# A change to a kernel

A Trainium2 kernel in raw Bass. Each change is traced through the code before it is run; then its result is given, and at the end why.

## The inputs

From the reference program:

~~~python
kernel_name = 'mk_seq_postln_d1_jaxref_r4_6d01df'
~~~

The reference program's inputs, by name, type and shape:

~~~text
L0_attn_x: float32 [16, 512, 256]
L0_attn_Wq: float32 [256, 256]
L0_attn_bq: float32 [256]
L0_attn_Wk: float32 [256, 256]
L0_attn_bk: float32 [256]
L0_attn_Wv: float32 [256, 256]
L0_attn_bv: float32 [256]
L0_attn_Wo: float32 [256, 256]
L0_attn_bo: float32 [256]
L0_ffn_wqkv: float32 [2, 256, 1536]
L0_ffn_q_scale: float32 [2, 64]
L0_ffn_k_scale: float32 [2, 64]
L0_ffn_wo: float32 [2, 512, 256]
L0_ffn_ln_g: float32 [2, 256]
L0_ffn_ln_b: float32 [2, 256]
L0_ffn_w1: float32 [2, 256, 1364]
L0_ffn_b1: float32 [2, 1364]
L0_ffn_w2: float32 [2, 682, 256]
L0_ffn_b2: float32 [2, 256]
~~~

## The kernel

This version passes the check below. Parts that the changes do not touch are left out, as marked.

~~~python
from contextlib import ExitStack
import numpy as np
import concourse.bass as bass
from concourse import mybir
F32 = mybir.dt.float32
F32R = mybir.dt.float32r
BF16 = mybir.dt.bfloat16
ACT = mybir.ActivationFunctionType
ALU = mybir.AluOpType
AX = mybir.AxisListType
P = 128
SEQS, SEQ, CH = 16, 512, 256
TILES = SEQ // P
CT = CH // P
HEADS, HDIM = 16, 16
JH = HEADS // CT
UNITS = TILES * TILES
# ... lines 18 to 24 left out
def exists(n):
    return not isinstance(n, int) or 0 <= n < SEQS
def less_at_of(ready_at, u):
    return [(i, 1) for i in range(4) if u == ready_at[i] + 2] + [(i, 0) for i in range(4) if u == ready_at[i] + 1]
def head_attention(nc, ctx, x_in, w, x_out, consts, W0=None, raw=None):
    ident, identr, half = consts["ident"], consts["identr"], consts["minus_half"]
    minus_identb = consts["minus_identb"]
    def sb(name, shape, dtype=F32):
        return ctx.enter_context(nc.sbuf_tensor("a_" + name, shape, dtype))
    def sem(name):
        return ctx.enter_context(nc.semaphore("a_" + name))
    def bank(name, shape=(P, 512)):
        return ctx.enter_context(nc.psum_tensor("a_" + name, list(shape), F32))
    wq, wk, wv, wo = (sb(n, [P, CT, CH]) for n in ("wq", "wk", "wv", "wo"))
    bq, bk = (sb(n, [P, CT]) for n in ("bq", "bk"))
    OUT, VALUE = 0, 1
    b_row, b_rest = sb("b_row", [1, 2, CH]), sb("b_rest", [1, 2, 2, CH])
    b_terms, b_rows = sb("b_terms", [1, 3, 2, CH], BF16), sb("b_rows", [3, 2, CH], BF16)
    ones_b = sb("ones_b", [3, P], BF16)
    x_tok = sb("x", [P, TILES, CH])
    x_res = [sb(f"xr{i}", [P, CH]) for i in range(2)]
    xT = sb("xT", [P, CT, SEQ])
    parts = [sb(f"parts{i}", [P, 3, CT, SEQ], BF16) for i in range(2)]
    qk8 = [[sb(f"{n}8{i}", [P, JH, CT, SEQ], BF16) for n in "qk"] for i in range(2)]
    v_pad = [sb(f"v{i}", [P, TILES, HEADS // 2, 64]) for i in range(2)]
    NE = 4
    probs = [sb(f"p{i}", [P, HEADS, P]) for i in range(NE)]
# ... lines 52 to 58 stand in the diff
    stats, carrier, mv = sb("stats", [P, 6]), sb("carrier", [P, 1]), [sb(f"mv{i}", [P, 2]) for i in range(2)]
# ... lines 60 to 67 stand in the diff
    B = [bank("B0"), bank("B1")]
    s_w = sem("weights_loaded")
    s_w0 = sem("next_weights_loaded")
    s_x = sem("x_loaded")
# ... lines 72 to 77 left out
    s_part = sem("part")
# ... lines 79 to 82 left out
    s_hm = sem("half_max")
    s_nm = sem("negmax")
# ... lines 85 to 88 left out
    s_lz = sem("ln_z")
# ... lines 90 to 96 left out
    s_r = sem("resid")
# ... lines 98 to 122 left out
        last = [(i, 2) for i in range(4) if u == READY_AT[i] + 2]
# ... lines 124 to 132 left out
    def _(sp):
# ... lines 134 to 147 left out
        for dst, name in ((wq, "Wq"), (wk, "Wk"), (wv, "Wv"), (wo, "Wo")):
            sp.dma_start(dst[:], w[name].rearrange("(k p) o -> p k o", p=P)).then_inc(s_w, 16)
        sp.dma_start(bq[:], w["bq"]).then_inc(s_w, 16)
        sp.dma_start(bk[:], w["bk"]).then_inc(s_w, 16)
        sp.dma_start(b_row[:, OUT], w["bo"].unsqueeze(0)).then_inc(s_w, 16)
        sp.dma_start(b_row[:, VALUE], w["bv"].unsqueeze(0)).then_inc(s_w, 16)
# ... lines 154 to 180 left out
        for i in range(2):
            sp.wait_ge(s_out[i], 16 * SEQS * TILES // 2)
        if W0 is not None:
            sp.wait_ge(s_w0, 16 * (LAYER_LOADS + 1))
    @block.gpsimd
    def _(pool):
# ... lines 187 to 195 left out
        def normalise(n, u):
            e = probs[u % NE][:, DVE_HEADS:]
            pool.wait_ge(s_zi, UNITS * n + u + 1)
            nc.gpsimd.tensor_tensor(e, e, zinv[u % 2][:].unsqueeze(1).to_broadcast([P, HEADS - DVE_HEADS, P]),
                                    ALU.mult).then_inc(s_pp, 1)
        def rstd_of(n, qt):
# ... lines 202 to 204 left out
            nc.gpsimd.tensor_tensor(rstd[qt % 2][:], vareps[qt % 2][:], half[:, 0:1], ALU.pow).then_inc(s_rs, 1)
# ... lines 206 to 220 left out
    def _(act):
# ... lines 222 to 233 left out
        def part_of_qk(n, i, part):
# ... lines 235 to 239 left out
            nc.scalar.activation(parts[which][:, part, ot], B[ot][:], ACT.Identity,
                                 bias=(bq, bk)[which][:, ot:ot + 1]).then_inc(s_part, 1)
        def ln_of_z(n, u):
# ... lines 243 to 245 left out
            nc.scalar.activation(ln_z[:], Z, ACT.Ln, scale=1.0 / Z_SCALE).then_inc(s_lz, 1)
            act.wait_ge(s_lz, U + 1)
            need(act, s_pp, U - 1)
            nc.scalar.activation(zinv[u % 2][:], ln_z[:], ACT.Exp, scale=-1.0).then_inc(s_zi, 1)
        def zinv_to_psum(n, u):
            U = UNITS * n + u
            need(act, s_av, U)
            nc.scalar.activation(ZI, ln_z[:], ACT.Exp, scale=-1.0).then_inc(s_zp, 1)
# ... lines 254 to 256 left out
        for i, part in ORDER:
# ... lines 258 to 261 left out
        def normalise_rows(nn, qt):
# ... lines 263 to 265 left out
            nc.scalar.activation(normed[qt % 2][:], resid[qt % 2][:], ACT.Identity, bias=shift[qt % 2][:, 0:1],
                                 scale=rstd[qt % 2][:, 0:1]).then_inc(s_n, 1)
        def one(n, par, r):
            for u in units_of(n):
                if exists(n):
                    U = UNITS * n + u
                    need(act, s_av, U - NE + 1)
                    for b in range(4):
                        hs = slice(4 * b, 4 * b + 4)
                        act.wait_ge(s_sub, 4 * U + b + 1)
                        nc.scalar.activation(probs[u % NE][:, hs], S[:, hs], ACT.Exp, scale=HDIM ** -0.5).then_inc(s_exp, 1)
# ... lines 277 to 285 left out
                if uu % TILES == TILES - 1 and exists(nn):
                    qt = uu // TILES
                    act.wait_ge(s_av, UNITS * nn + uu + 1)
                    need(act, s_Y, TILES * nn + qt - 1)
                    nc.scalar.activation(oT[qt % 2][:], O[:, 0:CT], ACT.Copy, scale=1.0 / Z_SCALE).then_inc(s_oT, 1)
# ... lines 291 to 302 left out
    def _(dve):
# ... lines 304 to 311 left out
        def one(n, par, r):
            for u in units_of(n):
                if exists(n):
                    U = UNITS * n + u
                    dve.wait_ge(s_S, 2 * U + 1)
# ... lines 317 to 327 stand in the diff
                if residual_now:
                    qt = ur // TILES
                    dve.wait_ge(s_Y, TILES * nr + qt + 1)
                    dve.wait_ge(s_xr[qt % 2], 16 * (2 * nr + qt // 2 + 1))
                    need(dve, s_n, TILES * nr + qt - 1)
                    nc.vector.tensor_tensor(resid[qt % 2][:], Y, x_res[qt % 2][:], ALU.add).then_inc(s_r, 1)
                if exists(nn):
                    dve.wait_ge(s_zp, UNITS * nn + uu + 1)
                    e = probs[uu % NE][:, :DVE_HEADS]
                    nc.vector.tensor_tensor(e, e, ZI.unsqueeze(1).to_broadcast([P, DVE_HEADS, P]),
                                            ALU.mult).then_inc(s_p, 1)
                nn, back, uu = lagged(n, u, 8, UNITS)
                if uu % TILES == TILES - 1 and exists(nn):
# ... lines 341 to 344 left out
                    nc.vector.tensor_scalar(shift[qt % 2][:], mv[qt % 2][:, 0:1], rstd[qt % 2][:, 0:1], -1.0,
                                            ALU.mult, ALU.mult).then_inc(s_sh, 1)
                nn, back, uu = lagged(n, u, 7, UNITS)
                if uu % TILES == TILES - 1 and exists(nn):
# ... lines 349 to 354 left out
                    nc.vector.tensor_scalar(vareps[qt % 2][:], mv[qt % 2][:, 1:2], EPS, None, ALU.add).then_inc(s_st, 1)
                nn, back, uu = lagged(n, u, 6, UNITS)
                if uu % TILES == TILES - 1 and exists(nn):
                    m = TILES * nn + uu // TILES
                    dve.wait_ge(s_r, m + 1)
# ... lines 360 to 362 left out
    def _(pe):
# ... lines 364 to 386 left out
        def less_part(n, i, part):
            which, ot = divmod(i, CT)
            pe.wait_ge(s_part, part_count(n, i, part))
            nc.tensor.matmul(B[ot][:], minus_identb[:], parts[which][:, part, ot], start=False, stop=True,
                             skip_group_check=True).then_inc(s_less, 1)
        def project_v(n, tile, k):
            j, t = divmod(tile, 2)
            if t == 0 and k == 0:
                piece_free(n, 6 + j)
                nc.tensor.matmul(B[j][:].rearrange("p (t c) -> p t c", t=2), ones_b[:],
                                 b_rows[:, VALUE].unsqueeze(1).to_broadcast([3, 2, CH]), start=True, stop=False,
                                 skip_group_check=True)
# ... lines 399 to 402 left out
        def output(n, uu):
# ... lines 404 to 407 left out
            for k in range(CT):
                last = nc.tensor.matmul(Y, oT[qt % 2][:, k], wo[:, k], start=False, stop=(k == CT - 1),
                                        skip_group_check=True)
# ... lines 411 to 425 left out
        def less_max(U, u):
            pe.wait_ge(s_nm, U + 1)
            for b in range(4):
                nc.tensor.matmul(S[:, 4 * b:4 * b + 4], identr[:],
                                 negmax[u % 2][:].unsqueeze(1).to_broadcast([P, 4, P]),
                                 start=False, stop=True, skip_group_check=True).then_inc(s_sub, 1)
        def times_v(nn, uu, pn, part):
            qt, kt = uu // TILES, uu % TILES
            t, e = divmod(part, 2)
            if part == 0:
                if kt == 0:
                    need(pe, s_oT, TILES * nn + qt)
                pe.wait_ge(s_p, UNITS * nn + uu + 1)
                if uu == 0:
                    pe.wait_ge(s_vv, 2 * nn + 2)
            if part == 2 * (DVE_HEADS // JH):
                pe.wait_ge(s_pp, UNITS * nn + uu + 1)
            for g in range(4):
                last = nc.tensor.matmul(
# ... lines 445 to 447 left out
                    skip_group_check=True)
            if part == 3:
                last.then_inc(s_av, 1)
        def sum_z(nn, uu, pair):
# ... lines 452 to 455 left out
            for j in (2 * pair, 2 * pair + 1):
                last = nc.tensor.matmul(Z, ident[:], z4[uu % 4][:, j], start=(j == 0), stop=(j == 3),
                                        skip_group_check=True)
# ... lines 459 to 475 left out
        def one(n, par, r):
            for u in units_of(n):
                ahead = exists(n) and exists(n + 1)
                if exists(n):
                    less_max(UNITS * n + u, u)
# ... lines 481 to 488 stand in the diff
                    if exists(n) and u < UNITS - 1:
                        scores_bank(n, par, r, u + 1, b)
                    elif ahead:
# ... lines 492 to 496 left out
                nn, back, uu = lagged(n, u, 3, UNITS)
                if exists(nn):
                    for part in range(4):
                        times_v(nn, uu, par if not back else 1 - par, part)
                for i, part in lesses:
                    if part == 0:
                        less_part(n + 1, i, part)
# ... lines 504 to 510 stand in the diff
                        pe.wait_ge(s_x, 16 * (n + 2))
                        transpose_x(n + 1)
                    for i in range(4):
# ... lines 514 to 521 left out
def make_constants(nc, ctx):
    def sb(name, shape, dtype=F32):
        return ctx.enter_context(nc.sbuf_tensor("c_" + name, shape, dtype))
    c = {"ident": sb("ident", [P, P]), "identr": sb("identr", [P, P], F32R),
         "identb": sb("identb", [P, P], BF16), "minus_identb": sb("minus_identb", [P, P], BF16),
         "minus_half": sb("half", [P, 16])}
    s_i = ctx.enter_context(nc.semaphore("c_identity"))
    with nc.Block() as block:
# ... lines 530 to 537 left out
        def _(dve):
            dve.wait_ge(s_i, 3)
            nc.vector.tensor_copy(c["identr"][:], c["ident"][:]).then_inc(s_i, 1)
            nc.vector.tensor_copy(c["identb"][:], c["ident"][:]).then_inc(s_i, 1)
            nc.vector.tensor_scalar(c["minus_identb"][:], c["ident"][:], -1.0, None, ALU.mult).then_inc(s_i, 1)
            dve.wait_ge(s_i, 6)
    return c
LAYERS = 2
LHEADS, LDIM = 8, 64
# ... lines 547 to 557 stand in the diff
    return n // SEQS
def load_layer(nc, ctx, tag):
    def sb(name, shape, dtype=F32):
        return ctx.enter_context(nc.sbuf_tensor(f"w{tag}_" + name, shape, dtype))
    return {"o": sb("o", [P, IH, CH]), "w2": sb("w2", [P, CHUNKS, CH]),
            "b1": sb("b1", [P, 2, CHUNKS]), "ln_g": sb("g", [P, CT]), "ln_b": sb("b", [P, CT])}
LAYER_LOADS = 7
SPLITS = [("wqkv", 0), ("w1", 0), ("wqkv", 1), ("w1", 1)]
def load_raw(engine, stage, w, j, sem):
    name, layer = SPLITS[j]
# ... lines 568 to 579 stand in the diff
        load(dst[name][:], w[name][layer])
def layers(nc, ctx, x_a, x_b, y_out, w, W, raw, consts):
    ident, half, identb = consts["ident"], consts["minus_half"], consts["identb"]
    def sb(name, shape, dtype=F32):
        return ctx.enter_context(nc.sbuf_tensor("b_" + name, shape, dtype))
    def sem(name):
        return ctx.enter_context(nc.semaphore("b_" + name))
    def bank(name, shape=(P, 512)):
        return ctx.enter_context(nc.psum_tensor("b_" + name, list(shape), F32))
    x_tok = [sb(f"x{i}", [P, TILES, CH]) for i in range(2)]
# ... lines 590 to 609 stand in the diff
    newton, three_halves = sb("newton", [P, 2 * LHEADS]), sb("three_halves", [P, 2 * LHEADS])
    rn = [sb(f"rn{i}", [P, 2 * LHEADS]) for i in range(2)]
# ... lines 612 to 618 stand in the diff
    rinv = sb("rinv", [P, LHEADS])
    PT = [sb(f"PT{i}", [P, 4, 2 * P]) for i in range(2)]
    oU = sb("oU", [P, IH, P])
# ... lines 622 to 625 left out
    hn = sb("hn", [P, CH])
    hnT = sb("hnT", [P, 2, CT, SEQ], F32R)
    hnT32 = sb("hnT32", [P, CT, P])
    a_sb = [sb(f"a{i}", [P, CHUNKS, 2 * P]) for i in range(2)]
    g_sb = [sb(f"g{i}", [P, CHUNKS, 2 * P]) for i in range(2)]
    xo = [sb(f"xo{i}", [P, 2, CH]) for i in range(2)]
# ... lines 632 to 635 left out
    X = [bank(f"X{i}") for i in range(3)]
    SB = bank("S", (P, 4, 2 * P))
    M = bank("M")
    F = [bank(f"F{i}", (P, 2, 2 * P)) for i in range(2)]
    s_w = sem("weights")
    s_c = sem("constants")
    s_tab = sem("tables")
# ... lines 643 to 661 left out
    s_rn = sem("norms")
    s_kr = sem("k_rotated")
    s_qkT = sem("qkT")
# ... lines 665 to 671 stand in the diff
    s_PTe = sem("PT_evacuated")
    s_AV = sem("av")
    s_ri = sem("row_sums_inverted")
# ... lines 675 to 685 left out
    s_F = sem("F")
# ... lines 687 to 690 left out
    s_w2 = sem("w2")
    s_xo = sem("xo")
    s_fs = sem("final_stats")
    s_fr = sem("final_rstd")
    s_y = sem("y")
    s_stored = [sem(f"stored{i}") for i in range(2)]
# ... lines 697 to 703 stand in the diff
    def output_half(n, w_):
        h, d = (1, 2) if w_ < 2 else (0, 1)
        return h, d, n - d
    def finished_half(n, w_):
        return (0 if w_ == 0 else 1), 2, n - 2
    def gated(engine, unit, n, w_, t):
# ... lines 710 to 712 left out
        cols = slice(t * P, (t + 1) * P)
        engine.wait_ge(s_ge, 2 * m + h + 1)
        engine.wait_ge(s_Fa, 3 * (TILES * m + 2 * h + 2))
        unit.tensor_tensor(a_sb[h][0:HC, 0:CHUNKS - 1, cols], a_sb[h][0:HC, 0:CHUNKS - 1, cols],
                           g_sb[h][0:HC, 0:CHUNKS - 1, cols], ALU.mult)
        unit.tensor_tensor(a_sb[h][0:LAST, CHUNKS - 1, cols], a_sb[h][0:LAST, CHUNKS - 1, cols],
                           g_sb[h][0:LAST, CHUNKS - 1, cols], ALU.mult).then_inc(s_um[t], 1)
# ... lines 720 to 729 left out
    def _(sp):
# ... lines 731 to 736 left out
        sp.dma_start(base_tab[:], w["tab"].rearrange("(t p) k d -> p t k d", p=P)).then_inc(s_w, 16)
        H = LDIM // 2
        for layer in range(LAYERS):
            for i, name in enumerate(("q_scale", "k_scale")):
                row = w[name][layer]
                sp.dma_start(srow[layer][:, 2 * i], row.partition_broadcast(P)).then_inc(s_w, 16)
                swapped = w[name + "_swapped"][layer]
                sp.dma_start(srow[layer][:, 2 * i + 1], swapped.partition_broadcast(P)).then_inc(s_w, 16)
        load_x(0, 0, 0, 0)
        def one(n, par, r, layer):
            for w_ in range(TILES):
# ... lines 748 to 752 left out
                n1, w1 = back(n, w_, 1)
                if tile_exists(T - 1):
# ... lines 755 to 757 left out
                    for lo, hi in ((0, 112), (112, 127)):
                        sp.dma_start(hs[lo + 1:hi + 1, w1], src[lo:hi]).then_inc(s_sh[w1], 16)
                    if w1 < TILES - 1:
                        sp.dma_start(hs[0:1, w1 + 1], src[127:128]).then_inc(s_sh[w1], 16)
                if w_ % 2 == 0:
                    h, d, m = finished_half(n, w_)
                    if seq_exists(m):
                        if layer(-d) == LAYERS - 1:
                            sp.wait_ge(s_y, 2 * (m - SEQS) + h + 1)
                            dst, src, s = y_out, y[h], m - SEQS
                        else:
                            sp.wait_ge(s_xo, 4 * m + 2 * h + 2)
                            dst, src, s = x_b, xo[h], m
                        sp.dma_start(dst[bass.ts(s, 1), h * 2 * P:(h + 1) * 2 * P, :].rearrange("a (t p) c -> p (a t) c", p=P),
                                     src[:]).then_inc(s_stored[h], 16)
                if w_ == (2 if isinstance(n, int) and n == SEQS + 1 else 1) and seq_exists(n + 1) and seq_exists(n):
                    need(sp, s_x2, TILES * n)
                    if isinstance(n, int) and SEQS <= n + 1 <= SEQS + 2:
                        for h in range(2):
                            sp.wait_ge(s_stored[h], 16 * (n - SEQS + 2 if n + 1 < SEQS + 2 else SEQS))
# ... lines 778 to 790 left out
    def _(pool):
        def rotate(t):
            pool.wait_ge(s_rot, 2 * t + 1)
            nc.gpsimd.tensor_tensor(t1[0][:], t1[0][:], t2[0][:], ALU.add).then_inc(s_qr, 1)
            pool.wait_ge(s_rot, 2 * t + 2)
            nc.gpsimd.tensor_tensor(t1[1][:], t1[1][:], t2[1][:], ALU.add).then_inc(s_ks, 1)
        def spread_inverses(t):
            pool.wait_ge(s_ri, t + 1)
            need(pool, s_R, t)
            nc.gpsimd.tensor_tensor(sq[:, 1], rinv[:].unsqueeze(2).to_broadcast([P, LHEADS, LDIM]),
                                    one_col[:].unsqueeze(2).to_broadcast([P, LHEADS, LDIM]), ALU.mult).then_inc(s_rw, 1)
        def norms(t, p):
            pool.wait_ge(s_gs, t + 1)
            nc.gpsimd.tensor_tensor(newton[:], guess[:], guess[:], ALU.mult).then_inc(s_nw, 1)
            pool.wait_ge(s_nw, 3 * t + 1)
            nc.gpsimd.tensor_tensor(newton[:], newton[:], ssc[:], ALU.mult).then_inc(s_nw, 1)
            pool.wait_ge(s_nw, 3 * t + 2)
            nc.gpsimd.tensor_tensor(newton[:], newton[:], three_halves[:], ALU.add).then_inc(s_nw, 1)
            pool.wait_ge(s_nw, 3 * t + 3)
            need(pool, s_pr, 2 * t - 2)
            nc.gpsimd.tensor_tensor(rn[p][:], newton[:], guess[:], ALU.mult).then_inc(s_rn, 1)
# ... lines 812 to 814 left out
        for i in range(2):
            nc.gpsimd.memset(hT1[i][:].bitcast(F32), 0.0).then_inc(s_c, 1)
            nc.gpsimd.memset(a_sb[i][:], 1.0).then_inc(s_c, 1)
            nc.gpsimd.memset(mask[i][:], 0.0).then_inc(s_c, 1)
# ... lines 819 to 827 left out
        def one(n, par, r, layer):
            for w_ in range(TILES):
# ... lines 830 to 832 left out
                if tile_exists(T - 2):
                    slot = (w_ - 2) % TILES
                    cols = slice(slot * P, (slot + 1) * P)
# ... lines 836 to 842 left out
                if w_ % 2 == 0:
                    h, d, m = finished_half(n, w_)
                    if seq_exists(m) and layer(-d) == LAYERS - 1:
                        j = 2 * (m - SEQS) + h
                        pool.wait_ge(s_fs, 6 * j + 6)
                        nc.gpsimd.tensor_tensor(frstd[:, :, 0], fve[:, :, 0], half[:, 0:2], ALU.pow).then_inc(s_fr, 1)
                if tile_exists(T - 1):
# ... lines 850 to 852 left out
                    nc.gpsimd.tensor_tensor(rstd[p][:, 0:1], ve[p][:, 0:1], half[:, 0:1], ALU.pow).then_inc(s_rs, 1)
# ... lines 854 to 859 left out
    def _(act):
# ... lines 861 to 868 left out
        def evacuate_hnT(T, n, w_, layer):
# ... lines 870 to 872 left out
            if tile_exists(T - 2):
# ... lines 874 to 876 left out
                for ct in range(CT):
                    for dst in (hnT[:, HIGH, ct, w2_ * P:(w2_ + 1) * P], hnT32[:, ct]):
                        last = nc.scalar.activation(dst, X[2][:, (2 + ct) * P:(3 + ct) * P], ACT.Identity,
                                                    bias=W2["ln_b"][:, ct:ct + 1], scale=W2["ln_g"][:, ct:ct + 1])
# ... lines 881 to 887 left out
        def squares(t):
            act.wait_ge(s_q, t + 1)
            need(act, s_ss, 2 * t - 1)
            nc.scalar.activation(sq[:, 0], X[0][:], ACT.Square).then_inc(s_sq, 1)
            act.wait_ge(s_k, t + 1)
            nc.scalar.activation(sq[:, 1], X[1][:], ACT.Square).then_inc(s_sq, 1)
        def guess_norms(t):
            act.wait_ge(s_ss, 2 * t + 2)
            nc.scalar.activation(ln_ss[:], ssc[:], ACT.Ln, scale=-2.0).then_inc(s_ls, 1)
            act.wait_ge(s_ls, t + 1)
            need(act, s_rn, t)
            nc.scalar.activation(guess[:], ln_ss[:], ACT.Exp, scale=-0.5).then_inc(s_gs, 1)
        def evacuate_v(t, w_):
            act.wait_ge(s_v, t + 1)
            need(act, s_AV, t - 2)
            nc.scalar.activation(v[:, w_], X[2][:], ACT.Copy).then_inc(s_ve, 1)
        def gate(T, i, w_, layer):
# ... lines 905 to 911 stand in the diff
            if j == 2:
                act.wait_ge(s_v, TILES * SEQS)
            if j == 3:
                act.wait_ge(s_F, 3 * TILES * SEQS)
# ... lines 916 to 925 left out
        def one(n, par, r, layer):
            for w_ in range(TILES):
# ... lines 928 to 932 left out
                if live:
                    act.wait_ge(s_qkT, 2 * T + 1)
                    nc.scalar.activation(qT[:, HIGH], X[0][:].rearrange("p (b q) -> p b q", q=P), ACT.Copy).then_inc(s_qkTe, 1)
# ... lines 936 to 983 left out
        def exps(T, w_, hf):
            act.wait_ge(s_nb, 2 * T + hf + 1)
            for e in range(2):
# ... lines 987 to 993 stand in the diff
            nc.scalar.activation(PT[hf][:, :, keys(w_)], SB[:, :, keys(w_)], ACT.Copy).then_inc(s_PTe, 1)
        sequences(act, one)
    @block.vector
    def _(dve):
        def rot_products(t, w_, layer):
            for i in range(2):
                dve.wait_ge(s_sq, 2 * t + i + 1)
                need(dve, s_qkT, 2 * t - 1 + i)
                src = X[i][:].rearrange("p (h d) -> p h d", d=LDIM)
                rows = tab[layer][:, w_]
                cos = rows[:, 2 * i].unsqueeze(1).to_broadcast([P, LHEADS, LDIM])
                sin = rows[:, 2 * i + 1].unsqueeze(1).to_broadcast([P, LHEADS, LDIM])
                H = LDIM // 2
# ... lines 1007 to 1010 left out
            nc.vector.tensor_reduce(out=ss[:].rearrange("p (a h) -> p a h", a=2), in_=sq[:], axis=AX.X, op=ALU.add
# ... lines 1012 to 1014 left out
            nc.vector.tensor_scalar(ssc[:], ss[:], 1e-24, -0.5, ALU.max, ALU.mult).then_inc(s_ss, 1)
        def scale_k(t, p):
            dve.wait_ge(s_rn, t + 1)
            nc.vector.tensor_tensor(t1[1][:], t1[1][:], rn[p][:, LHEADS:2 * LHEADS].unsqueeze(2)
                                    .to_broadcast([P, LHEADS, LDIM]), ALU.mult).then_inc(s_kr, 1)
        def low_qkT(T, i, p):
            dst, high = ((qT[:, LOW], qT[:, HIGH]), (kT[:, LOW, :, p], kT[:, HIGH, :, p]))[i]
            dve.wait_ge(s_qkTe, 2 * T + i + 1)
            nc.vector.tensor_tensor(dst, X[i][:].rearrange("p (b q) -> p b q", q=P), high, ALU.subtract
# ... lines 1024 to 1036 stand in the diff
            dve.wait_ge(s_Fg, 3 * (T - TILES) + i + 1)
            nc.vector.tensor_scalar(a_sb[w_ // 2][0:rows, c], F[i % 2][0:rows, 0],
                                    W[layer(-1)]["b1"][0:rows, 0, c:c + 1], None, ALU.add).then_inc(s_Fa, 1)
        def split_low(j):
# ... lines 1041 to 1043 left out
        def low_hT(T, w_):
            p = (w_ + 1) % 2
            dve.wait_ge(s_hTe, T + 2)
            nc.vector.tensor_tensor(hT0[p][:, LOW], X[2][:, 0:P], hT0[p][:, HIGH], ALU.subtract)
            nc.vector.tensor_tensor(hT1[p][:, LOW, 1:P + 1], X[2][:, P:2 * P], hT1[p][:, HIGH, 1:P + 1], ALU.subtract)
            last_col = zero_col[:] if (w_ + 1) % TILES == TILES - 1 else X[2][:, 2 * P - 1:2 * P]
            nc.vector.tensor_tensor(hT1[1 - p][:, LOW, 0:1], last_col, hT1[1 - p][:, HIGH, 0:1], ALU.subtract
                                    ).then_inc(s_hTl, 1)
        dve.wait_ge(s_c, 14)
        split_low(0)
        low_hT(-1, 3)
        dve.wait_ge(s_w, WEIGHTS)
# ... lines 1056 to 1062 stand in the diff
        def one(n, par, r, layer):
            for w_ in range(TILES):
                T = TILES * n + w_
                p = w_ % 2
                live, feed = tile_exists(T), seq_exists(n - 1)
                if tile_exists(T - 2):
                    dve.wait_ge(s_rs, T - 1)
                    need(dve, s_hn, T - 3)
                    nc.vector.tensor_scalar(shift[p][:, 0:1], mv[p][:, 0:1], rstd[p][:, 0:1], -1.0,
                                            ALU.mult, ALU.mult).then_inc(s_lsh, 1)
# ... lines 1073 to 1090 left out
                if tile_exists(T - 1):
# ... lines 1092 to 1094 left out
                    nc.vector.tensor_tensor(x2[p1][:, w1_], M[:, 0:CH], x_tok[p1][:, w1_], ALU.add).then_inc(s_x2, 1)
# ... lines 1096 to 1111 left out
                if tile_exists(T - 1):
# ... lines 1113 to 1123 left out
                    nc.vector.tensor_scalar(ve[q][:, 0:1], mv[q][:, 1:2], EPS, None, ALU.add).then_inc(s_st, 1)
                h, d, m = output_half(n, w_)
                if seq_exists(m):
# ... lines 1127 to 1130 left out
                    nc.vector.tensor_tensor(xo[h][:, t], F[1][:, t], x2[pm][:, 2 * h + t], ALU.add).then_inc(s_xo, 1)
# ... lines 1132 to 1138 left out
        def final_stats(m, h):
            j = 2 * (m - SEQS) + h
            dve.wait_ge(s_xo, 4 * m + 2 * h + 2)
            dve.wait_ge(s_x0[h], 16 * (m - SEQS + 1))
            nc.vector.tensor_tensor(xo[h][:], xo[h][:], x0[h][:], ALU.add).then_inc(s_fs, 1)
# ... lines 1144 to 1151 left out
            nc.vector.tensor_scalar(fve[:, :, 0], fmv[:, :, 1], EPS, None, ALU.add).then_inc(s_fs, 1)
# ... lines 1153 to 1161 left out
    def _(pe):
        PART_PAIRS = [(HIGH, HIGH), (HIGH, LOW), (LOW, HIGH)]
# ... lines 1164 to 1185 left out
        def projection_ready(t, layer):
            pe.wait_ge(s_hTl, t + 1)
            if isinstance(t, int) and t % (TILES * SEQS) == 0:
                pe.wait_ge(s_split, SPLITS.index(("wqkv", layer)) + 1)
            need(pe, s_qkTl, 2 * t)
        def project(i, signal):
            for k in range(CT):
                for a, b in PART_PAIRS:
                    last = nc.tensor.matmul(X[i][:], hT_of(k, a), wqkv[:, b, k, i * INNER:(i + 1) * INNER],
                                            start=(k == 0 and (a, b) == PART_PAIRS[0]),
                                            stop=(k == CT - 1 and (a, b) == PART_PAIRS[-1]))
            last.then_inc(signal, 1)
        tile_parity = {}
        def hT_of(k, part):
            p = tile_parity["next"]
            return hT0[p][:, part] if k == 0 else hT1[p][:, part, 0:P]
# ... lines 1202 to 1212 stand in the diff
                for e in range(2):
                    rows = slice(64 * e, 64 * e + 64)
# ... lines 1215 to 1221 stand in the diff
            for i in range(4):
                for a in range(1 if w_ == 0 else 2):
                    last = nc.tensor.transpose(SB[:, i, a * P:(a + 1) * P], probs[hf][:, i, a * P:(a + 1) * P], ident[:])
            last.then_inc(s_PT, 1)
        def times_v(t, w_, hf):
            pe.wait_ge(s_PTe, 2 * t + hf + 1)
            slots = 1 if w_ == 0 else 2
            for ps in range(2):
                b = 2 * hf + ps
                for a in range(slots):
                    for e in range(2):
                        rows, h = slice(64 * e, 64 * e + 64), 2 * b + e
                        last = nc.tensor.matmul(M[rows, b * P:(b + 1) * P],
# ... lines 1235 to 1238 left out
            if hf == 1:
                last.then_inc(s_AV, 1)
        def hidden(T, i, w_, layer):
            f = 3 * (T - TILES) + i
            c, hf = 3 * (w_ % 2) + i, w_ // 2
            if i == 0:
                if w_ % 2 == 0:
                    pe.wait_ge(s_hnl, T - 2)
                if isinstance(T, int) and T % (TILES * SEQS) == TILES:
                    pe.wait_ge(s_split, SPLITS.index(("w1", layer(-1))) + 1)
                need(pe, s_Fa, f)
            elif i == 1:
                need(pe, s_Fa, f - 2)
# ... lines 1252 to 1261 stand in the diff
                                                start=(k == 0 and (a, b) == PART_PAIRS[0]),
                                                stop=(k == CT - 1 and (a, b) == PART_PAIRS[-1]))
            last.then_inc(s_F, 1)
# ... lines 1265 to 1272 left out
        def one(n, par, r, layer):
            for w_ in range(TILES):
# ... lines 1275 to 1327 left out
                if seq_exists(m):
                    t = w_ % 2
                    pe.wait_ge(s_um[t], 2 * m + h + 1)
                    if feed:
                        pe.wait_ge(s_Fa, 3 * (T - TILES) + 2)
                    else:
                        pe.wait_ge(s_xo, T - 6)
                    for c in range(CHUNKS):
                        rows = HC if c < CHUNKS - 1 else LAST + 1
                        last = nc.tensor.matmul(F[1][:, t], a_sb[h][0:rows, c, t * P:(t + 1) * P],
                                                W[layer(-d)]["w2"][0:rows, c], start=(c == 0), stop=(c == CHUNKS - 1))
                    last.then_inc(s_w2, 1)
                if live:
                    transpose_probs(T, w_, 1)
                if isinstance(n, int) and n == ALL_SEQS + 1 and w_ == 2:
                    break
        sequences(pe, one)
def rotary_tables():
    d = np.arange(0, LDIM, 2, dtype=np.float32)
    t = np.arange(SEQ, dtype=np.float32)
    freqs = t[:, None] * (np.float32(1.0) / np.float32(10000.0) ** (d / np.float32(LDIM)))[None, :]
    base = (d + np.float32(0.4 * LDIM)) / np.float32(1.4 * LDIM)
# ... lines 1350 to 1356 stand in the diff
    x_a = nc.dram_tensor("x_after_heads", (SEQS, SEQ, CH), F32).ap()
    x_b = nc.dram_tensor("x_after_layer", (SEQS, SEQ, CH), F32).ap()
    with ExitStack() as ctx:
        consts = make_constants(nc, ctx)
        W0 = load_layer(nc, ctx, 0)
        raw = ctx.enter_context(nc.sbuf_tensor("raw_weights", [P, CT, 3 * INNER], F32))
# ... lines 1363 to 1367 left out
def kernel(**inputs):
    import concourse.bacc as bacc
    from concourse.bass_utils import run_bass_kernel_spmd
    g = {name[3:]: np.asarray(value) for name, value in inputs.items()}
    def head_order(a):
        return a.reshape(a.shape[:-1] + (CT, JH, HDIM)).swapaxes(-1, -2).reshape(a.shape)
# ... lines 1374 to 1379 stand in the diff
        "x": g["attn_x"],
        "Wq": head_order(g["attn_Wq"].T), "Wk": head_order(g["attn_Wk"].T),
# ... lines 1382 to 1388 stand in the diff
        "q_scale_swapped": swapped(g["ffn_q_scale"]), "k_scale_swapped": swapped(g["ffn_k_scale"]),
        "tab": rotary_tables(),
    }
    arrays = {name: np.ascontiguousarray(a) for name, a in arrays.items()}
    nc = bacc.Bacc("TRN2", target_bir_lowering=False, num_devices=1)
    w = {name: nc.dram_tensor(f"in_{name}", a.shape, F32, kind="ExternalInput").ap() for name, a in arrays.items()}
    out = nc.dram_tensor("out_0", (SEQS, SEQ, CH), F32, kind="ExternalOutput").ap()
# ... lines 1396 to 1398 left out
~~~

## The check

Each version is built for the chip and then run in the instruction-level simulator with its race detector on. The run must end, and the outputs must be finite and agree with the reference within bounds. A version can fail by a data race, a semaphore race, a deadlock, NaN or inf, wrong values, a read of memory that it has not written, or a refusal by the build. The simulator fills memory that was never written with NaN and refuses most reads of bytes that still belong to an earlier tile. The race detector takes semaphore waits and drains, with what follows from them, as order. Queue order serves between TensorE's matmuls and transposes, except in the row-tile case below; on another engine it does not order a compute instruction's write after an earlier compute instruction's read, whatever the distance. It also counts as data races, when nothing orders them, two engines on one PSUM bank and 32-partition quadrant, reads included; two matmuls from different row tiles of one tiling mode into one bank and quadrant; and two Pool instructions in which different Q7 cores both read or both write the same 16 partitions, the cores being counted from each operand's start partition. A wait on an engine's compute instruction covers its earlier compute instructions. Most reads of SBUF or PSUM bytes last written under another tensor's name are refused, padding included.

## Change 1, to the kernel above

~~~diff
--- before.py
+++ after.py
@@ -52,7 +52,7 @@
     z8, z4 = sb("z8", [P, 8, P]), [sb(f"z4{i}", [P, 4, P]) for i in range(4)]
     zinv = [sb(f"zi{i}", [P, P]) for i in range(2)]
     negmax = [sb(f"nm{i}", [P, P], F32R) for i in range(2)]
-    half_max = sb("half_max", [P, 2, P])
+    high_max = sb("high_max", [P, P])
     ln_z = sb("ln_z", [P, P])
     oT = [sb(f"oT{i}", [P, CT, P]) for i in range(2)]
     resid = [sb(f"r{i}", [P, CH]) for i in range(2)]
@@ -60,8 +60,8 @@
     vareps, rstd, shift = ([sb(f"{n}{i}", [P, 1]) for i in range(2)] for n in ("ve", "rs", "sh"))
     normed = [sb(f"n{i}", [P, CH]) for i in range(2)]
     S = bank("S", (P, HEADS, P))
-    O = bank("O", (P, CT + 1, P))
-    ZI = O[:, CT]
+    O = bank("O", (P, CT + 2, P))
+    ZI, LOW_MAX = O[:, CT], O[:, CT + 1]
     YZ = bank("YZ", (P, 2, CH))
     Y = YZ[:, 0]
     Z = YZ[:, 1, :P]
@@ -317,11 +317,11 @@
                     need(dve, s_nm, U)
                     for half in range(2):
                         dve.wait_ge(s_S, 2 * U + half + 1)
-                        nc.vector.tensor_reduce(out=half_max[:, half], in_=S[:, 8 * half:8 * half + 8].rearrange("p h q -> p q h"),
+                        nc.vector.tensor_reduce(out=(LOW_MAX, high_max[:])[half], in_=S[:, 8 * half:8 * half + 8].rearrange("p h q -> p q h"),
                                                 axis=AX.X, op=ALU.max, negate=True).then_inc(s_hm, 1)
                     dve.wait_ge(s_hm, 2 * U + 2)
                     need(dve, s_sub, 4 * U - 4)
-                    nc.vector.tensor_tensor(negmax[u % 2][:], half_max[:, 0], half_max[:, 1], ALU.min).then_inc(s_nm, 1)
+                    nc.vector.tensor_tensor(negmax[u % 2][:], LOW_MAX, high_max[:], ALU.min).then_inc(s_nm, 1)
                 nn, back, uu = lagged(n, u, 3, UNITS)
                 nr, _, ur = lagged(n, u, 5, UNITS)
                 residual_now = ur % TILES == TILES - 1 and exists(nr)
@@ -481,8 +481,7 @@
                 nn, _, uu = lagged(n, u, 2, UNITS)
                 if exists(nn):
                     nr, _, ur = lagged(n, u, 5, UNITS)
-                    if ur % TILES == TILES - 1 and exists(nr):
-                        pe.wait_ge(s_r, TILES * nr + ur // TILES + 1)
+                    pass
                 for b in range(4):
                     if exists(nn) and b in (0, 2):
                         sum_z(nn, uu, b // 2)
@@ -504,7 +503,6 @@
                 nz, _, uz = lagged(n, u, 2, UNITS)
                 nn, _, uu = lagged(n, u, 4, UNITS)
                 if uu % TILES == TILES - 1 and exists(nn):
-                    pe.wait_ge(s_lz, UNITS * nz + uz + 1 if exists(nz) else UNITS * SEQS)
                     output(nn, uu)
                 if ahead:
                     if u == T_AT:
@@ -547,11 +545,15 @@
 INNER = LHEADS * LDIM
 HID = int(CH * 4 * 2 / 3)
 CHUNKS = -(-HID // P)
-HC = -(-HID // CHUNKS)
-LAST = HID - (CHUNKS - 1) * HC
+HC = P
+FULL = (CHUNKS - 1) * HC
+LAST = HID - FULL
+GATE_AT = P // 2
+W1_COLS = 2 * FULL + GATE_AT + LAST
 ALL_SEQS = LAYERS * SEQS
 ALL_TILES = ALL_SEQS * TILES
-MASKED = -1e30
+MASKED = 1e30
+LARGEST = 3.4e38
 PAIRS = INNER // P
 IH = INNER // P
 def layer_of(n):
@@ -568,12 +570,11 @@
     src = w[name][layer].rearrange("(k p) o -> p k o", p=P)
     engine.dma_start(stage[:, :, 0:src.shape[-1]], src).then_inc(sem, 16)
 def start_layer_loads(engine, dst, w, layer, sem):
-    full = (CHUNKS - 1) * HC
     def load(out, src):
         engine.dma_start(out, src).then_inc(sem, 16)
     load(dst["o"][:], w["wo2"][layer].rearrange("(k p) o -> p k o", p=P))
-    load(dst["w2"][0:HC, 0:CHUNKS - 1], w["w2"][layer, 0:full].rearrange("(k p) o -> p k o", p=HC))
-    load(dst["w2"][0:LAST, CHUNKS - 1], w["w2"][layer, full:HID])
+    load(dst["w2"][0:HC, 0:CHUNKS - 1], w["w2"][layer, 0:FULL].rearrange("(k p) o -> p k o", p=HC))
+    load(dst["w2"][0:LAST, CHUNKS - 1], w["w2"][layer, FULL:HID])
     load(dst["w2"][LAST:LAST + 1, CHUNKS - 1], w["b2"][layer:layer + 1])
     load(dst["b1"][0:HC], w["b1"][layer])
     for name in ("ln_g", "ln_b"):
@@ -590,20 +591,20 @@
     x2 = [sb(f"x2{i}", [P, TILES, CH]) for i in range(2)]
     base_tab = sb("base_tab", [P, TILES, 4, LDIM])
     tab = [sb("tab0", [P, TILES, 4, LDIM]), base_tab]
-    srow = [sb(f"srow{i}", [P, 4, LDIM]) for i in range(LAYERS)]
     mask = [sb(f"mask{i}", [P, 2, P], BF16) for i in range(2)]
     zero_col = sb("zero_col", [P, 1])
     one_col = sb("one_col", [P, 1])
     carrier = sb("carrier", [P, 1])
     HIGH, LOW = 0, 1
     wqkv = sb("wqkv", [P, 2, CT, 3 * INNER], F32R)
-    w1 = sb("w1", [P, 2, CT, 2 * HID], F32R)
+    w1 = sb("w1", [P, 2, CT, W1_COLS], F32R)
     hT0 = [sb(f"hT0{i}", [P, 2, P], F32R) for i in range(2)]
     hT1 = [sb(f"hT1{i}", [P, 2, P + 2], F32R) for i in range(2)]
     sq = sb("sq", [P, 2, LHEADS, LDIM])
     rwide = sq[:, 1].rearrange("p h d -> p (h d)")
     t1 = [sb(f"t1{i}", [P, LHEADS, LDIM]) for i in range(2)]
     t2 = [sb(f"t2{i}", [P, LHEADS, LDIM]) for i in range(2)]
+    srow = [t2[0][:, 4 * i:4 * i + 4] for i in range(LAYERS)]
     ss = sb("ss", [P, 2 * LHEADS])
     ssc = sb("ssc", [P, 2 * LHEADS])
     ln_ss, guess = sb("ln_ss", [P, 2 * LHEADS]), sb("guess", [P, 2 * LHEADS])
@@ -612,7 +613,6 @@
     qT = sb("qT", [P, 2, PAIRS, P], F32R)
     kT = sb("kT", [P, 2, PAIRS, 2, P], F32R)
     v = sb("v", [P, TILES, INNER])
-    mx = sb("mx", [P, 4])
     nb = [sb(f"nb{i}", [P, 4]) for i in range(2)]
     probs = [sb(f"p{i}", [P, 4, 2 * P]) for i in range(2)]
     rs = [sb(f"rs{i}", [P, LHEADS]) for i in range(2)]
@@ -665,7 +665,6 @@
     s_qkTe = sem("qkT_evacuated")
     s_qkTl = sem("qkT_low")
     s_S = sem("scores")
-    s_mx = sem("row_max")
     s_nb = sem("exp_bias")
     s_pr = sem("probs")
     s_PT = sem("probs_transposed")
@@ -697,7 +696,7 @@
     WEIGHTS = 16 * (LAYER_LOADS + 1 + 8)
     block = ctx.enter_context(nc.Block())
     def split_weights(j):
-        dst, cols = (wqkv, 3 * INNER) if SPLITS[j][0] == "wqkv" else (w1, 2 * HID)
+        dst, cols = (wqkv, 3 * INNER) if SPLITS[j][0] == "wqkv" else (w1, W1_COLS)
         return raw[:, :, 0:cols], dst[:, HIGH], dst[:, LOW]
     def split_at(n, w_):
         return {(0, 2): 1, (SEQS - 1, 2): 2, (SEQS, 3): 3}.get((n, w_)) if isinstance(n, int) else None
@@ -905,7 +904,8 @@
             c = 3 * (w_ % 2) + i
             rows = HC if c < CHUNKS - 1 else LAST
             act.wait_ge(s_F, 3 * (T - TILES) + i + 1)
-            nc.scalar.activation(g_sb[w_ // 2][0:rows, c], F[i % 2][0:rows, 1], ACT.Identity,
+            gates = F[i % 2][0:rows, 1] if c < CHUNKS - 1 else F[i % 2][GATE_AT:GATE_AT + rows, 0]
+            nc.scalar.activation(g_sb[w_ // 2][0:rows, c], gates, ACT.Identity,
                                  bias=W[layer(-1)]["b1"][0:rows, 1, c:c + 1]).then_inc(s_Fg, 1)
         def split_high(j):
             need(act, s_raw, 16 * j)
@@ -987,7 +987,7 @@
                 for ps in range(2):
                     i, h = 2 * e + ps, 4 * hf + 2 * ps + e
                     last = nc.scalar.activation(probs[hf][:, i, keys(w_)], SB[:, i, keys(w_)], ACT.Exp,
-                                                bias=nb[hf][:, i:i + 1], scale=rn[w_ % 2][:, h:h + 1],
+                                                bias=nb[hf][:, i:i + 1], scale=-1.0,
                                                 accum_out=rs[w_ % 2][:, h:h + 1])
             last.then_inc(s_pr, 1)
         def evacuate_PT(w_, hf):
@@ -1024,13 +1024,15 @@
                                     ).then_inc(s_qkTl, 1)
         def row_max(T, w_, hf):
             cols = slice(0, P) if w_ == 0 else slice(0, 2 * P)
+            hidden_keys = mask[w_ % 2][:].rearrange("p a q -> p (a q)")[:, cols]
             dve.wait_ge(s_S, 2 * T + hf + 1)
-            nc.vector.tensor_reduce(out=mx[:], in_=SB[:, :, cols], axis=AX.X, op=ALU.max).then_inc(s_mx, 1)
-            dve.wait_ge(s_mx, 2 * T + hf + 1)
-            nc.vector.scalar_tensor_tensor(
-                out=nb[hf][:].rearrange("p (e s) -> p e s", e=2), in0=mx[:].rearrange("p (e s) -> p e s", e=2),
-                scalar=-1.0, in1=rn[w_ % 2][:, 4 * hf:4 * hf + 4].rearrange("p (s e) -> p e s", e=2),
-                op0=ALU.mult, op1=ALU.mult).then_inc(s_nb, 1)
+            for e in range(2):
+                for ps in range(2):
+                    i, h = 2 * e + ps, 4 * hf + 2 * ps + e
+                    last = nc.vector.tensor_tensor_reduce(
+                        out=SB[:, i, cols], in0=SB[:, i, cols], in1=hidden_keys, scale=rn[w_ % 2][:, h:h + 1],
+                        scalar=LARGEST, op0=ALU.add, op1=ALU.min, accum_out=nb[hf][:, i:i + 1])
+            last.then_inc(s_nb, 1)
         def value(T, i, w_, layer):
             c = 3 * (w_ % 2) + i
             rows = HC if c < CHUNKS - 1 else LAST
@@ -1056,7 +1058,7 @@
         for layer in range(LAYERS):
             need(dve, s_tab, TILES * layer)
             for t in range(TILES):
-                nc.vector.tensor_tensor(tab[layer][:, t], base_tab[:, t], srow[layer][:], ALU.mult).then_inc(s_tab, 1)
+                nc.vector.tensor_tensor(tab[layer][:, t], base_tab[:, t], srow[layer], ALU.mult).then_inc(s_tab, 1)
         dve.wait_ge(s_tab, LAYERS * TILES)
         rot_products(0, 0, 0)
         scale_k(0, 0)
@@ -1202,11 +1204,6 @@
         def scores(T, w_, hf):
             need(pe, s_PTe, 2 * T + hf)
             cols = keys(w_)
-            m = mask[w_ % 2][:].rearrange("p a q -> p (a q)")[:, cols]
-            for e in range(2):
-                nc.tensor.matmul(SB[:, 2 * e:2 * e + 2, cols], identb[:],
-                                 m.unsqueeze(1).to_broadcast([P, 2, cols.stop]), start=True, stop=False,
-                                 skip_group_check=True)
             if hf == 0:
                 pe.wait_ge(s_qkTl, 2 * T + 2)
             for ps in range(2):
@@ -1215,7 +1212,8 @@
                     for a, b in PART_PAIRS:
                         last = nc.tensor.matmul(SB[:, 2 * e + ps, cols], qT[rows, a, 2 * hf + ps],
                                                 kT[rows, b, 2 * hf + ps].rearrange("p a q -> p (a q)")[:, cols],
-                                                start=False, stop=True, skip_group_check=True)
+                                                start=(ps == 0 and (a, b) == PART_PAIRS[0]),
+                                                stop=(ps == 1 and (a, b) == PART_PAIRS[-1]), skip_group_check=True)
             last.then_inc(s_S, 1)
         def transpose_probs(T, w_, hf):
             pe.wait_ge(s_pr, 2 * T + hf + 1)
@@ -1252,10 +1250,10 @@
                 need(pe, s_xo, T - 6)
             else:
                 pe.wait_ge(s_Fa, f - 1)
-            size = HC if c < CHUNKS - 1 else LAST
-            for part in range(2):
+            size = HC if c < CHUNKS - 1 else GATE_AT + LAST
+            for part in range(2 if c < CHUNKS - 1 else 1):
                 for k in range(CT):
-                    col = part * HID + c * HC
+                    col = part * FULL + c * HC if c < CHUNKS - 1 else 2 * FULL
                     for a, b in PART_PAIRS:
                         last = nc.tensor.matmul(F[i % 2][0:size, part], w1[:, a, k, col:col + size],
                                                 hnT[:, b, k, hf * 2 * P:(hf + 1) * 2 * P],
@@ -1350,7 +1348,7 @@
     scale = base[None, :] ** ((t - np.float32(SEQ // 2)) / np.float32(64.0))[:, None]
     cos, sin = np.cos(freqs), np.sin(freqs)
     both = lambda a, b: np.concatenate([a, b], axis=1)
-    q = [np.float32(8.0) * both(cos * scale, cos * scale), np.float32(8.0) * both(-sin * scale, sin * scale)]
+    q = [np.float32(-8.0) * both(cos * scale, cos * scale), np.float32(-8.0) * both(-sin * scale, sin * scale)]
     k = [both(cos / scale, cos / scale), both(-sin / scale, sin / scale)]
     return np.stack(q + k, axis=1).astype(np.float32)
 def build(nc, w, y_out):
@@ -1374,6 +1372,10 @@
     def on_partitions(a, size=P):
         a = np.concatenate([a, np.zeros(a.shape[:-1] + (-a.shape[-1] % size,), a.dtype)], axis=-1)
         return np.moveaxis(a.reshape(a.shape[:-1] + (-1, size)), -1, 1)
+    def hidden_columns(a):
+        values, gates = a[..., :HID], a[..., HID:]
+        gap = np.zeros(a.shape[:-1] + (GATE_AT - LAST,), a.dtype)
+        return np.concatenate([values[..., :FULL], gates[..., :FULL], values[..., FULL:], gap, gates[..., FULL:]], axis=-1)
     def swapped(a):
         return np.concatenate([a[..., LDIM // 2:], a[..., :LDIM // 2]], axis=-1)
     arrays = {
@@ -1382,7 +1384,7 @@
         "Wv": g["attn_Wv"].T, "Wo": g["attn_Wo"].T,
         "bq": head_order(g["attn_bq"]).reshape(CT, P).T, "bk": head_order(g["attn_bk"]).reshape(CT, P).T,
         "bv": g["attn_bv"], "bo": g["attn_bo"],
-        "wqkv": g["ffn_wqkv"], "wo2": g["ffn_wo"], "w1": g["ffn_w1"], "w2": g["ffn_w2"],
+        "wqkv": g["ffn_wqkv"], "wo2": g["ffn_wo"], "w1": hidden_columns(g["ffn_w1"]), "w2": g["ffn_w2"],
         "b1": on_partitions(g["ffn_b1"].reshape(LAYERS, 2, HID), HC), "b2": g["ffn_b2"],
         "ln_g": on_partitions(g["ffn_ln_g"]), "ln_b": on_partitions(g["ffn_ln_b"]),
         "q_scale": g["ffn_q_scale"], "k_scale": g["ffn_k_scale"],
~~~

### Trace

1. The hunks, in order.
- `half_max` (SBUF) goes; `high_max` [P, P] comes.
- `O` grows to (P, CT + 2, P); `LOW_MAX = O[:, CT + 1]` is new, in PSUM.
- VectorE's half-0 reduce writes `LOW_MAX`, half 1 writes `high_max`; the `min` into `negmax` reads both.
- TensorE loses `pe.wait_ge(s_r, ...)` before `sum_z` (bank `YZ`).
- TensorE loses `pe.wait_ge(s_lz, ...)` before `output` (bank `YZ`).
- Constants: `HC = P`, `FULL`, `LAST`, `GATE_AT`, `W1_COLS`, `MASKED` positive, `LARGEST`.
- `w2` loads use `FULL`.
- `srow` becomes a view of `t2[0]`; `w1` and `split_weights` use `W1_COLS`.
- `mx` and `s_mx` go.
- `gate` reads the last chunk at partition `GATE_AT` of slot 0 of `F`.
- `exps` uses `scale=-1.0`.
- `row_max` becomes four in-place `tensor_tensor_reduce` on `SB`, accumulating into `nb`.
- The `tab` product reads the `srow` view.
- `scores` loses the mask matmuls; new `start` and `stop`.
- `hidden` merges value and gate for the last chunk.
- Host: q tables negated, `hidden_columns` reorders `w1`.

2. Space and legality in `head_attention`. CT = 2, so `O` is 4 × 128 × 4 = 2048 bytes a partition, exactly one bank, where it was 1536. `LOW_MAX` is bytes 1536 to 2047, beside the `times_v` output (0 to 1023) and `ZI` (1024 to 1535). The write is fp32 and the `min` has one PSUM input, so both operands are legal. `high_max` is written by the half-1 reduce and read after `dve.wait_ge(s_hm, 2 * U + 2)`.

3. Who else uses bank `O`? The Trainium skill, "PSUM — Partial Sum Buffer", states that two engines on one bank and quadrant collide whatever columns they touch. `LOW_MAX` spans all 128 partitions. The other engines' uses are `times_v` on TensorE (the output line is left out; `O[:, 0:CT]` is copied by ScalarE after `s_av`), `zinv_to_psum` on ScalarE writing `ZI`, and the ScalarE `oT` copy.

4. Is the `LOW_MAX` write of unit U ordered after `times_v`? TensorE's trip u runs `less_max(U)`, `sum_z` for U-2 with `scores_bank(u + 1)`, then `times_v` for U-3. The scores of unit U are therefore issued in trip U-1, before that trip's `times_v` of unit U-4.
- The reduce waits on `s_S >= 2U + 1` and `s_nm >= U`. The first covers matmuls up to the scores in trip U-1, not the `times_v` behind them. The second is VectorE's own count.
- `times_v(U-4)` waits on `s_p >= U-3`, which VectorE raises in its trip U-1, the last normalisation before the reduce of trip U.
- U = 0 to 3: unit U-4 does not exist, and no `times_v` is at risk.
- U = 4: VectorE raises `s_p` to 1 in trip 3. TensorE passes `pe.wait_ge(s_p, 1)` and writes unit 0 into `O`. VectorE moves to trip 4, needs `s_S >= 9` and `s_nm >= 4`, and writes `LOW_MAX`. No printed wait of VectorE names `s_av`. The omitted VectorE lines at lags 8, 7 and 6 have no existing unit this early.
- U = 100 (n = 6, u = 4): waits `s_S >= 201`, `s_nm >= 100`, against `times_v` of unit 96. The last `s_zp` wait seen was for unit 96, behind `need(act, s_av, 96)`, which covers `times_v` up to unit 95 only.
- U = 255: the same gap against unit 251.
In the other direction, `times_v(U-4)` waits on nothing that the trip-U reduce raises. A VectorE write and a TensorE write meet on bank `O` with no order on any schedule: a data race.

5. ScalarE on the same bank. `zinv_to_psum` waits on `s_av` alone, and the `oT` copy on `s_av` and `s_Y`. Their places in ScalarE's trip are partly left out, so their order against `LOW_MAX` is not traced. The finding of step 4 stands without them.

6. The removed `s_r` wait. `Y = YZ[:, 0]` and `Z = YZ[:, 1, :P]` share one 2048-byte bank. First case: n = 0, u = 8, so ur = 3. `output` wrote `Y` in trip 7, VectorE reads `Y` in its trip 8 after `s_Y >= 1`, and TensorE's `sum_z` of unit 6 writes `Z` in trip 8. The only printed wait ahead of it is `less_max` with `s_nm >= 9`, raised before the `resid` add in VectorE's program. Lines 452 to 455 of `sum_z` are left out. On the printed lines nothing orders the read of `Y` against the write of `Z`: a second bank conflict.

7. The removed `s_lz` wait. At u = 7, `output` writes `Y` while ScalarE's `ln_of_z` reads `Z` for unit 5, summed in this trip. The old wait was `s_lz >= 6`. The `times_v` just before waits on `s_p >= 5` and `s_pp >= 5`, which follow `ln_of_z` of unit 4 only. Lines 404 to 407 are left out; the printed ones leave the pair open.

8. Hidden-layer shapes. HID = 682, CHUNKS = 6, FULL = 640, LAST = 42, GATE_AT = 64, W1_COLS = 1280 + 64 + 42 = 1386, within the 1536 columns of `raw`. `hidden_columns` gives 640 + 640 + 42 + 22 + 42 = 1386. The last chunk has size 106 at column 1280: values on partitions 0 to 41, gates on 64 to 105, which is what `gate` reads. That activation reads PSUM from partition 64 with bias and output from 0; the Trainium skill does not say whether ScalarE operands must share a start partition. `b1` pads 682 to 768, six chunks of 128. The bias row of `w2` sits at partition 42 with `rows = LAST + 1`, and `gated` touches only `0:LAST` there. `w1` grows by 352 bytes, against 2048 freed by `srow`.

9. `srow` in `t2[0]`. The views are heads 0 to 3 and 4 to 7, under one tensor name. The DMAs count into `s_w`, the products follow `dve.wait_ge(s_w, WEIGHTS)`, and `dve.wait_ge(s_tab, LAYERS * TILES)` precedes `rot_products(0, 0, 0)`, closing the write after read.

10. `scores` and `row_max`. `SB` is (P, 4, 256): slots 0 and 1 in one bank for e = 0, slots 2 and 3 in the other, so the two row tiles stay apart. `start` on ps = 0 clears the bank's bits, and ps = 1 overwrites its own columns and then adds. With q negated, in0 = -s, the output is (-s + mask) · rn if the scale follows op0, `nb` is its minimum, and exp(-out + nb) is the shifted softmax; masked keys at +1e30 give 0. The Trainium skill does not say how `tensor_tensor_reduce` applies its scale. `exps` follows `s_nb`, whose wait on the last instruction covers the earlier three. VectorE now reads `mask`, whose fill lies partly in omitted lines. All of this runs after `head_attention`.

11. Weighing. A build refusal of `tensor_tensor_reduce` or of the offset gate activation would come first, but no printed line or stated rule shows one. Step 4 is certain on every schedule and is met at unit 4 of the first sequence; steps 7 and 6 follow at units 7 and 8 on bank `YZ`. The forecast is a data race, a PSUM bank conflict on `O` between the `LOW_MAX` reduce and `times_v`.

Verdict before the run: it fails with a data race (chance of passing: 3 in 100).

### Result

The version failed with a data race.

~~~text
PsumBankConflict: PSUM bank conflict (core 0): Activation WRITE(a_O) and the earlier DVE WRITE(a_O) both use PSUM bank 4, partitions 0-31, and nothing orders them: the earlier instruction is DVE instruction #18 and engine Activation is only synchronized with DVE instructions through #17.
Prior Instruction I-8543 : DVE TensorReduce wait:S[a_scores]>=7 out=[dt.float32@a_O_set+384:[[512, 128], [1, 128]]] in=[dt.float32@a_S_set:[[2048, 128], [1, 128], [128, 8]]] op=AluOpType.max axis=AxisListType.X negate=True  update:S[a_half_max]++1
Current Instruction I-3274 : ACT Activation out=[dt.float32@a_O_set+256:[[512, 128], [1, 128]]] in=[dt.float32@a_ln_z_set:[[128, 128], [1, 128]], 0, -1, 0] func=ActivationFunctionType.Exp  update:S[a_zinv_in_psum]++1
~~~

## Trying a fix

The message pairs ScalarE's `zinv_to_psum` write, float offset 256 (`ZI`), with VectorE's half-0 reduce, offset 384 (`LOW_MAX`). The reduce waits for `a_scores >= 7`, which is 2U + 1, so U = 3. ScalarE is ordered after VectorE only through #17, and the reduce is #18. `zinv_to_psum` waits on `s_av` and reads `ln_z`; neither follows that reduce. Disjoint columns do not help: bank 4 and partitions 0-31 are shared. `LOW_MAX = O[:, CT + 1]` set this off. Step 4 found the same bank unguarded against `times_v`; step 5 left this pair open. The low half needs storage outside bank `O`; SBUF removes both pairs without new waits. The deleted `s_r` and `s_lz` waits leave steps 6 and 7 open on bank `YZ`, so both need to return.

~~~diff
--- before.py
+++ after.py
@@ -53,5 +53,5 @@
     zinv = [sb(f"zi{i}", [P, P]) for i in range(2)]
     negmax = [sb(f"nm{i}", [P, P], F32R) for i in range(2)]
-    high_max = sb("high_max", [P, P])
+    LOW_MAX, high_max = sb("low_max", [P, P])[:], sb("high_max", [P, P])
     ln_z = sb("ln_z", [P, P])
     oT = [sb(f"oT{i}", [P, CT, P]) for i in range(2)]
@@ -61,6 +61,6 @@
     normed = [sb(f"n{i}", [P, CH]) for i in range(2)]
     S = bank("S", (P, HEADS, P))
-    O = bank("O", (P, CT + 2, P))
-    ZI, LOW_MAX = O[:, CT], O[:, CT + 1]
+    O = bank("O", (P, CT + 1, P))
+    ZI = O[:, CT]
     YZ = bank("YZ", (P, 2, CH))
     Y = YZ[:, 0]
@@ -482,5 +482,6 @@
                 if exists(nn):
                     nr, _, ur = lagged(n, u, 5, UNITS)
-                    pass
+                    if ur % TILES == TILES - 1 and exists(nr):
+                        pe.wait_ge(s_r, TILES * nr + ur // TILES + 1)
                 for b in range(4):
                     if exists(nn) and b in (0, 2):
@@ -504,4 +505,5 @@
                 nn, _, uu = lagged(n, u, 4, UNITS)
                 if uu % TILES == TILES - 1 and exists(nn):
+                    pe.wait_ge(s_lz, UNITS * nz + uz + 1 if exists(nz) else UNITS * SEQS)
                     output(nn, uu)
                 if ahead:
~~~

With `LOW_MAX` in SBUF, the reduce no longer touches bank `O`, and both waits guard bank `YZ` as in the passing version. The two maxima take 1024 bytes a partition, exactly what `half_max` took, and no semaphore count changes. The risk lies in the layers, which the failed run never reached: the in-place `tensor_tensor_reduce`, its scale and minimum, the reads of `mask`, and the merged last chunk. They trace as sound, but partly rest on left-out lines. Chance of passing: 80 in 100.

The patched version passed the check.

The run confirms that `LOW_MAX` in SBUF ends the reported conflict and that the layer hunks pass; it was not run on a chip. The patch cures the fault. It gives up the PSUM home of the low half, with the 512 bytes of SBUF that this saved, and both wait removals. No run tested the restored `s_r` and `s_lz` waits alone, so their need is not proven. No further printed place needs mending.

## Why change 1 failed

The rule comes from the Trainium skill, "PSUM — Partial Sum Buffer": two engines on one bank and quadrant collide even on disjoint columns. A chip is harmed when the writes overlap, with status 1004 and a colliding write mostly dropped. Before the change both halves lay in SBUF. VectorE's remaining use of `O` was the `ZI` read, held after the write by `s_zp` and before the next write by `s_p` and then `s_av`.

The trace in hindsight. Step 3 decided it by listing the bank's users, ScalarE included. The predicted bank was right and the partner was not. Step 11 is false in forecasting the conflict "between the `LOW_MAX` reduce and `times_v`", met at unit 4. The reported partner is `zinv_to_psum`, against unit 3's reduce, the pair step 5 left untraced. Step 4's race rests on left-out `scores_bank` and `times_v` lines, steps 6 and 7 on left-out `sum_z` and `output` lines; no run reports them. The doubts of steps 8 and 10 close for the check: the patched version keeps the offset gate activation and `tensor_tensor_reduce`, and its outputs agree within bounds.

To carry over. When a buffer moves from SBUF into spare columns of a PSUM bank, check the new accesses against every other engine's use of that bank in the same quadrants. Start from the pipeline's first trips, where a wait such as `need(act, s_av, U)` has a count of 0.
